# List-scheduler priorities across batches (finer start grain, per-batch lean) and the scratch buffer of the output-layer column step

A Trainium2 kernel in raw Bass, reviewed for correctness before it was run.

## The reference

~~~python
import numpy as np
import jax
import jax.numpy as jnp
def _softmax(x, axis=-1):
    return jax.nn.softmax(x, axis=axis)
def _gelu(x):
    return jax.nn.gelu(x, approximate=True)
def _silu(x):
    return jax.nn.silu(x)
def _sigmoid(x):
    return jax.nn.sigmoid(x)
def _layernorm(x, axis=-1, eps=1e-05):
    m = jnp.mean(x, axis=axis, keepdims=True)
    v = jnp.var(x, axis=axis, keepdims=True)
    return (x - m) / jnp.sqrt(v + eps)
def _scatter_add(tgt, idx, src, axis=0):
    return tgt.at[idx].add(src)
def _segment_sum(src, seg, n):
    return jax.ops.segment_sum(src, seg, n)
kernel_name = 'mk_adj_preln_d4_adj_r2_b0b21a'
def setup_inputs(seed: int=0):
    np.random.seed(seed)
    _w = jnp.asarray
    def _rec_inputs():
        import jax
        import jax.numpy as jnp
        _gk = jax.random.key(seed)
        x = -0.000929 + 1 * jax.random.normal(jax.random.fold_in(_gk, 1), (32, 256, 256), jnp.float32)
        _a = jax.random.bernoulli(jax.random.fold_in(_gk, 2), 0.0625, (256, 256))
        adj = _a.astype(jnp.int32)
        return (x, adj)
    x, adj = _rec_inputs()
    def _L0_gnn_setup():
        import jax, jax.numpy as jnp
        import numpy as np
        B, K, DIN, DOUT = (32, 64, 256, 256)
        key = jax.random.key(seed)
        k1, k2, k3, k4 = jax.random.split(key, 4)
        x = jax.random.normal(k1, (B, K, DIN), dtype=jnp.float32)
        adj = jax.random.randint(k2, (K, K), 0, 2, dtype=jnp.int32)
        W = jax.random.normal(k3, (DOUT, 2 * DIN), dtype=jnp.float32) * 0.02
        b = jax.random.normal(k4, (DOUT,), dtype=jnp.float32) * 0.02
        return {'x': x, 'adj': adj, 'W': W, 'b': b}
    _L0_gnn_all = _L0_gnn_setup()
    _L0_gnn_in = {k: v for k, v in _L0_gnn_all.items() if k in ('W', 'b')}
    del _L0_gnn_all
    def _L1_gnn_setup():
        import jax, jax.numpy as jnp
        import numpy as np
        B, N, D = (8, 1024, 256)
        NEG_SLOPE = 0.2
        key = jax.random.key(seed)
        k1, k2, k3, k4, k5 = jax.random.split(key, 5)
        x = jax.random.normal(k1, (B, N, D), dtype=jnp.float32)
        adj = jax.random.randint(k2, (N, N), 0, 2, dtype=jnp.int32)
        adj = jnp.maximum(adj, jnp.eye(N, dtype=jnp.int32))
        W = jax.random.normal(k3, (D, D), dtype=jnp.float32) * (1.0 / np.sqrt(D))
        a_src = jax.random.normal(k4, (D,), dtype=jnp.float32) * (1.0 / np.sqrt(D))
        a_dst = jax.random.normal(k5, (D,), dtype=jnp.float32) * (1.0 / np.sqrt(D))
        return {'x': x, 'adj': adj, 'W': W, 'a_src': a_src, 'a_dst': a_dst}
    _L1_gnn_all = _L1_gnn_setup()
    _L1_gnn_in = {k: v for k, v in _L1_gnn_all.items() if k in ('W', 'a_src', 'a_dst')}
    del _L1_gnn_all
    def _L2_gnn_setup():
        import jax, jax.numpy as jnp
        import numpy as np
        D_MODEL = 256
        NUM_HEADS = 8
        D_HEAD = D_MODEL // NUM_HEADS
        B, N = (4, 1024)
        key = jax.random.key(seed)
        ks = jax.random.split(key, 10)
        s = 1.0 / np.sqrt(D_MODEL)
        inp = {'h': jax.random.normal(ks[0], (B, N, D_MODEL), dtype=jnp.float32), 'adj': jax.random.randint(ks[1], (N, N), 0, 2, dtype=jnp.int32), 'Wq': jax.random.uniform(ks[2], (D_MODEL, D_MODEL), jnp.float32, -s, s), 'bq': jax.random.uniform(ks[3], (D_MODEL,), jnp.float32, -s, s), 'Wk': jax.random.uniform(ks[4], (D_MODEL, D_MODEL), jnp.float32, -s, s), 'bk': jax.random.uniform(ks[5], (D_MODEL,), jnp.float32, -s, s), 'Wv': jax.random.uniform(ks[6], (D_MODEL, D_MODEL), jnp.float32, -s, s), 'bv': jax.random.uniform(ks[7], (D_MODEL,), jnp.float32, -s, s), 'Wo': jax.random.uniform(ks[8], (D_MODEL, D_MODEL), jnp.float32, -s, s), 'bo': jax.random.uniform(ks[9], (D_MODEL,), jnp.float32, -s, s)}
        return inp
    _L2_gnn_all = _L2_gnn_setup()
    _L2_gnn_in = {k: v for k, v in _L2_gnn_all.items() if k in ('Wq', 'bq', 'Wk', 'bk', 'Wv', 'bv', 'Wo', 'bo')}
    del _L2_gnn_all
    def _L3_gnn_setup():
        import jax, jax.numpy as jnp
        import numpy as np
        LEAKY_ALPHA = 0.01
        NEG_INF = -1000000000.0
        LN_EPS = 1e-05
        def _gat_heads(x, adj, W, a):
            O = W.shape[-1]
            Wh = jnp.einsum('bnf,hfo->bhno', x, W)
            f1 = jnp.einsum('bhno,ho->bhn', Wh, a[:, :O])
            f2 = jnp.einsum('bhno,ho->bhn', Wh, a[:, O:])
            e = f1[:, :, :, None] + f2[:, :, None, :]
            e = jnp.where(e > 0, e, LEAKY_ALPHA * e)
            e = jnp.where(adj[None, None] > 0, e, NEG_INF)
            attn = jax.nn.softmax(e, axis=-1)
            return jnp.einsum('bhnm,bhmo->bhno', attn, Wh)
        key = jax.random.key(seed)
        ks = jax.random.split(key, 10)
        B, N, F_in, F_hid, H, F_out, D_ff = (8, 1024, 256, 256, 4, 256, 256)
        s = 0.05
        return {'enc_inputs': jax.random.normal(ks[0], (B, N, F_in), jnp.float32), 'adj': jax.random.randint(ks[1], (N, N), 0, 2, jnp.int32), 'W_heads': jax.random.normal(ks[2], (H, F_in, F_hid), jnp.float32) * s, 'a_heads': jax.random.normal(ks[3], (H, 2 * F_hid), jnp.float32) * s, 'W_out': jax.random.normal(ks[4], (H * F_hid, F_out), jnp.float32) * s, 'a_out': jax.random.normal(ks[5], (2 * F_out,), jnp.float32) * s, 'w1': jax.random.normal(ks[6], (F_out, D_ff), jnp.float32) * s, 'b1': jnp.zeros((D_ff,), jnp.float32), 'w2': jax.random.normal(ks[7], (D_ff, F_out), jnp.float32) * s, 'b2': jnp.zeros((F_out,), jnp.float32), 'ln_gamma': jnp.ones((F_out,), jnp.float32), 'ln_beta': jnp.zeros((F_out,), jnp.float32)}
    _L3_gnn_all = _L3_gnn_setup()
    _L3_gnn_in = {k: v for k, v in _L3_gnn_all.items() if k in ('W_heads', 'a_heads', 'W_out', 'a_out', 'w1', 'b1', 'w2', 'b2', 'ln_gamma', 'ln_beta')}
    del _L3_gnn_all
    return {'x': x, 'adj': adj, 'L0_gnn_W': _L0_gnn_in['W'], 'L0_gnn_b': _L0_gnn_in['b'], 'L1_gnn_W': _L1_gnn_in['W'], 'L1_gnn_a_src': _L1_gnn_in['a_src'], 'L1_gnn_a_dst': _L1_gnn_in['a_dst'], 'L2_gnn_Wq': _L2_gnn_in['Wq'], 'L2_gnn_bq': _L2_gnn_in['bq'], 'L2_gnn_Wk': _L2_gnn_in['Wk'], 'L2_gnn_bk': _L2_gnn_in['bk'], 'L2_gnn_Wv': _L2_gnn_in['Wv'], 'L2_gnn_bv': _L2_gnn_in['bv'], 'L2_gnn_Wo': _L2_gnn_in['Wo'], 'L2_gnn_bo': _L2_gnn_in['bo'], 'L3_gnn_W_heads': _L3_gnn_in['W_heads'], 'L3_gnn_a_heads': _L3_gnn_in['a_heads'], 'L3_gnn_W_out': _L3_gnn_in['W_out'], 'L3_gnn_a_out': _L3_gnn_in['a_out'], 'L3_gnn_w1': _L3_gnn_in['w1'], 'L3_gnn_b1': _L3_gnn_in['b1'], 'L3_gnn_w2': _L3_gnn_in['w2'], 'L3_gnn_b2': _L3_gnn_in['b2'], 'L3_gnn_ln_gamma': _L3_gnn_in['ln_gamma'], 'L3_gnn_ln_beta': _L3_gnn_in['ln_beta']}
def reference(x, adj, L0_gnn_W, L0_gnn_b, L1_gnn_W, L1_gnn_a_src, L1_gnn_a_dst, L2_gnn_Wq, L2_gnn_bq, L2_gnn_Wk, L2_gnn_bk, L2_gnn_Wv, L2_gnn_bv, L2_gnn_Wo, L2_gnn_bo, L3_gnn_W_heads, L3_gnn_a_heads, L3_gnn_W_out, L3_gnn_a_out, L3_gnn_w1, L3_gnn_b1, L3_gnn_w2, L3_gnn_b2, L3_gnn_ln_gamma, L3_gnn_ln_beta):
    import jax
    import jax.numpy as jnp
    def _L0_gnn_ref(x, adj, W, b):
        import jax, jax.numpy as jnp
        import numpy as np
        B, K, DIN, DOUT = (32, 64, 256, 256)
        Din = x.shape[-1]
        Wi, Wj = (W[:, :Din], W[:, Din:])
        mi = jnp.einsum('bkd,od->bko', x, Wi)
        mj = jnp.einsum('bkd,od->bko', x, Wj)
        a = adj.astype(x.dtype)
        deg = a.sum(axis=1)
        out = deg[None, :, None] * (mi + b) + jnp.einsum('ij,bjo->bio', a, mj)
        return out
    def _L1_gnn_ref(x, adj, W, a_src, a_dst):
        import jax, jax.numpy as jnp
        import numpy as np
        B, N, D = (8, 1024, 256)
        NEG_SLOPE = 0.2
        Wh = jnp.einsum('bnd,de->bne', x, W)
        e_src = jnp.einsum('bnd,d->bn', Wh, a_src)
        e_dst = jnp.einsum('bnd,d->bn', Wh, a_dst)
        logits = e_src[:, :, None] + e_dst[:, None, :]
        logits = jnp.where(logits >= 0, logits, NEG_SLOPE * logits)
        mask = (adj == 0)[None, :, :]
        logits = jnp.where(mask, -jnp.inf, logits)
        attn = jax.nn.softmax(logits, axis=-1)
        attn = jnp.nan_to_num(attn, nan=0.0)
        out = jnp.einsum('bnm,bmd->bnd', attn, Wh)
        return out
    def _L2_gnn_ref(h, adj, Wq, bq, Wk, bk, Wv, bv, Wo, bo):
        import jax, jax.numpy as jnp
        import numpy as np
        D_MODEL = 256
        NUM_HEADS = 8
        D_HEAD = D_MODEL // NUM_HEADS
        B, N = (4, 1024)
        b, n, _ = h.shape
        def split_heads(x):
            return x.reshape(b, n, NUM_HEADS, D_HEAD).transpose(0, 2, 1, 3)
        q = split_heads(h @ Wq.T + bq)
        k = split_heads(h @ Wk.T + bk)
        v = split_heads(h @ Wv.T + bv)
        scale = 1.0 / np.sqrt(D_HEAD)
        scores = jnp.einsum('bhqd,bhkd->bhqk', q, k) * scale
        mask = (adj == 0)[None, None, :, :]
        scores = jnp.where(mask, -jnp.inf, scores)
        attn = jax.nn.softmax(scores, axis=-1)
        out = jnp.einsum('bhqk,bhkd->bhqd', attn, v)
        out = out.transpose(0, 2, 1, 3).reshape(b, n, D_MODEL)
        return out @ Wo.T + bo
    def _L3_gnn_ref(enc_inputs, adj, W_heads, a_heads, W_out, a_out, w1, b1, w2, b2, ln_gamma, ln_beta):
        import jax, jax.numpy as jnp
        import numpy as np
        LEAKY_ALPHA = 0.01
        NEG_INF = -1000000000.0
        LN_EPS = 1e-05
        def _gat_heads(x, adj, W, a):
            O = W.shape[-1]
            Wh = jnp.einsum('bnf,hfo->bhno', x, W)
            f1 = jnp.einsum('bhno,ho->bhn', Wh, a[:, :O])
            f2 = jnp.einsum('bhno,ho->bhn', Wh, a[:, O:])
            e = f1[:, :, :, None] + f2[:, :, None, :]
            e = jnp.where(e > 0, e, LEAKY_ALPHA * e)
            e = jnp.where(adj[None, None] > 0, e, NEG_INF)
            attn = jax.nn.softmax(e, axis=-1)
            return jnp.einsum('bhnm,bhmo->bhno', attn, Wh)
        B, N, _ = enc_inputs.shape
        h = jax.nn.elu(_gat_heads(enc_inputs, adj, W_heads, a_heads))
        h = jnp.transpose(h, (0, 2, 1, 3)).reshape(B, N, -1)
        out = _gat_heads(h, adj, W_out[None], a_out[None])[:, 0]
        out = jax.nn.elu(out)
        ffn = jnp.maximum(out @ w1 + b1, 0.0) @ w2 + b2
        y = ffn + out
        mu = jnp.mean(y, axis=-1, keepdims=True)
        var = jnp.var(y, axis=-1, keepdims=True)
        return (y - mu) / jnp.sqrt(var + LN_EPS) * ln_gamma + ln_beta
    h = jnp.maximum(_layernorm(x, axis=-1), 0.0)
    x = x + _L0_gnn_ref(h, adj, L0_gnn_W, L0_gnn_b)
    h = jnp.maximum(_layernorm(x, axis=-1), 0.0)
    x = x + _L1_gnn_ref(h, adj, L1_gnn_W, L1_gnn_a_src, L1_gnn_a_dst)
    h = jnp.maximum(_layernorm(x, axis=-1), 0.0)
    x = x + _L2_gnn_ref(h, adj, L2_gnn_Wq, L2_gnn_bq, L2_gnn_Wk, L2_gnn_bk, L2_gnn_Wv, L2_gnn_bv, L2_gnn_Wo, L2_gnn_bo)
    h = jnp.maximum(_layernorm(x, axis=-1), 0.0)
    x = x + _L3_gnn_ref(h, adj, L3_gnn_W_heads, L3_gnn_a_heads, L3_gnn_W_out, L3_gnn_a_out, L3_gnn_w1, L3_gnn_b1, L3_gnn_w2, L3_gnn_b2, L3_gnn_ln_gamma, L3_gnn_ln_beta)
    return x
_drawn_inputs = setup_inputs
def setup_inputs(seed=0):
    import zlib
    import numpy as np
    out = dict(_drawn_inputs(seed))
    spreads = {'L3_gnn_b1': (0.0, 0.341),
     'L3_gnn_b2': (0.0, 0.1),
     'L3_gnn_ln_gamma': (1.0, 0.2),
     'L3_gnn_ln_beta': (0.0, 0.38)}
    factors = {'L1_gnn_a_src': 27.498,
     'L1_gnn_a_dst': 4.685,
     'L2_gnn_Wq': 8.0,
     'L2_gnn_bq': 64.0,
     'L2_gnn_Wk': 8.0,
     'L2_gnn_bk': 64.0,
     'L2_gnn_bv': 8.0,
     'L2_gnn_bo': 6.823,
     'L3_gnn_a_heads': 8.0,
     'L3_gnn_a_out': 8.0}
    for name, (base, spread) in spreads.items():
        noise = np.random.default_rng([zlib.crc32(name.encode()), seed]).standard_normal(out[name].shape)
        drawn = base * np.exp(spread * noise) if base else spread * noise
        out[name] = jnp.asarray(drawn.astype(out[name].dtype))
    for name, factor in factors.items():
        out[name] = (out[name] * factor).astype(out[name].dtype)
    return out
~~~

## The kernel before

This version passed the check below.

Parts that the change does not touch are left out, as marked.

~~~python
import concourse.bass as bass
from concourse import mybir
from contextlib import ExitStack
def adj_preln_kernel(nc, x, adj, adj_t, L0_W_t, L0_b, L1_W, L1_a_src, L1_a_dst,
                     Wq_t, bq, Wk_t, bk, Wv_t, bv, Wo_t, bo,
                     W_heads, a_heads, W_out, a_out, w1, b1, w2, b2, gamma, beta, out):
    F32, F32R = mybir.dt.float32, mybir.dt.float32r
    F16, BF16, I32 = mybir.dt.float16, mybir.dt.bfloat16, mybir.dt.int32
    ALU, ACT, AX = mybir.AluOpType, mybir.ActivationFunctionType, mybir.AxisListType
    B, N, D = x.shape
    P = 128
    C = N // P
    assert N == D == 2 * P
    HQ = 8
    DH = D // HQ
    HG = W_heads.shape[0]
    SCALE = float(DH) ** -0.5
    BIG = 1.0e30
    EPS = 1e-5
    SLOPE = [0.2] + [0.01] * (HG + 1)
    GOUT = HG + 1
    WC = D + 2
    VC = 3 * DH + 1
    BANK = 512
    PARTS = ((0, 0), (0, 1), (1, 0))
    XB, XI, PT = 4, 2, 2
    ctx = ExitStack()
    with ctx:
        def sb(name, shape, dt=F32):
            return ctx.enter_context(nc.sbuf_tensor(name, shape, dt))
        def sem(name):
            return ctx.enter_context(nc.semaphore(name))
# ... lines 33 to 55 left out
        b1_c = sb("b1_c", [P, C])
        aout_b = sb("aout_b", [P, 2, D])
        ident = sb("ident", [P, P])
        pow_half = sb("pow_half", [P, C])
# ... lines 60 to 76 left out
        whs = [sb(f"whs{k}", [P, 2, C, D], F32R) for k in range(HG)]
        tb3 = [sb(f"tb3{k}", [P, C, N]) for k in range(2)]
        ea3 = [sb(f"ea3{k}", [P, C, N]) for k in range(2)]
        eb3 = sb("eb3", [P, C, N])
        pT3 = [sb(f"pT3{k}", [P, 2, C, N], F32R) for k in range(PT)]
        rb = sb("rb", [P, C, N])
# ... lines 83 to 98 left out
        NORMS = range(5)
# ... lines 100 to 103 left out
        ps = ctx.enter_context(nc.psum_tensor("ps", [P, 8 * BANK], F32))
        BX1, BY1, BA, BB, BV, BJ, BX, BY = range(8)
        def bank(k):
            return ps[:, k * BANK:(k + 1) * BANK].rearrange("p (c n) -> p c n", c=2)
# ... lines 108 to 117 left out
        def tb(g):
            return tb1 if g == 0 else tb3[g % 2]
        def ea(g):
            return ea1 if g == 0 else ea3[g % 2]
        def eb(g):
            return eb1 if g == 0 else eb3
        def pT(g):
            return pT1 if g == 0 else pT3[g % PT]
# ... lines 126 to 130 left out
        loaded = [sem(f"loaded{k}") for k in range(XI)]
        lent = [t[:] for t in (lg[0], lg[1], pb[0], pb[1], cx, rb, fu, ea3[0], ea3[1], eb3, tb3[0], tb3[1], tb1, ea1, eb1)]
        adj_i, adjt_i, adj_f, adjt_f, linked = lent[-5:]
        NST = len(lent)
# ... lines 135 to 145 left out
        NU = len(units)
        avecs = [(L1_a_src, L1_a_dst)] + [(a_heads[h, 0:D], a_heads[h, D:2 * D]) for h in range(HG)]
        avec = [t[:] for t in xs[1:]]
        avec += [t.bitcast(F32).rearrange("p t c n -> p (t c n)").rearrange("p (k n) -> p k n", k=2) for t in pT16]
        assert len(avec) >= len(avecs) and NU <= 2 * NST
        stage = [lent[n % NST] for n in range(NU)]
        def bcast(v):
# ... lines 153 to 168 left out
        with nc.Block() as block:
            @block.sync
            def _(sp):
# ... lines 172 to 181 left out
                for n in range(4):
                    load(n)
                sp.dma_start(aout_b[:, 0, :], bcast(a_out[0:D])).then_inc(vectors_in, 16)
                sp.dma_start(aout_b[:, 1, :], bcast(a_out[D:2 * D])).then_inc(vectors_in, 16)
                for k, (a, b) in enumerate(avecs):
                    sp.dma_start(avec[k][:, 0, :], bcast(a)).then_inc(vectors_in, 16)
# ... lines 188 to 222 left out
            def _(dve):
                step = 0
                def chain(ins):
                    nonlocal step
                    step += 1
                    ins.then_inc(made, 1)
                    dve.wait_ge(made, step)
                dve.wait_ge(adj_in, 32)
                dve.tensor_copy(adjt_f, adjt_i.bitcast(I32))
# ... lines 232 to 263 left out
        TE, SC, VE, PO, SY = range(5)
        HOP = ((0.0, 0.2, 0.2, 0.2, 0.2), (0.22, 0.15, 0.15, 0.17, 0.2), (0.25, 0.13, 0.13, 0.16, 0.2),
# ... lines 266 to 268 left out
        def norm_chain(a, n, *src):
            a("stats", n, VE, 0.68, ago("rows", n) if n < 4 else ago("final"), *src)
            a("aggr", n, VE, 0.19, ("stats", n))
            a("var", n, VE, 0.11, ("aggr", n))
# ... lines 273 to 305 left out
        def elu_of(a, g):
            a("elu_relu", g, SC, 0.53, ("attend", g))
            a("elu_exp", g, SC, 0.54, ("elu_relu", g))
            a("elu", g, VE, 0.6, ("elu_exp", g), *((("hid_lo", g - 1),) if 1 < g < GOUT else ()),
              ago("final") if g == GOUT else None)
        def layers_0_1(a):
            a("load", 0, SY, 0.05, ago("rows", 0, XI), ago("x_deg", 0, XI))
# ... lines 313 to 355 left out
                a("smin", h, VE, 0.69, ("scores", h), ("s_exp", h - 2), ("v_r", 0))
                a("s_exp", h, SC, 0.8, ("smin", h), ("p_T", h - 2), ("v_c", 0))
                a("p_T", h, TE, 0.44, ("s_exp", h), ("pT16_lo", h - 1))
                a("pT16_hi", h, SC, 0.5, ("p_T", h), ("values", h - 2))
                a("pT16_lo", h, VE, 0.6, ("pT16_hi", h))
                a("values", h, TE, 0.37, ("pT16_lo", h), ("gather", h // 2 - 1) if h % 2 == 0 else ("values", h - 1))
                if h % 2:
                    a("gather", h // 2, VE, 0.6, ("values", h), ("normal", h // 2 - 1))
                    a("normal", h // 2, VE, 0.27, ("gather", h // 2))
            transposed(a, TR_CTX, ("normal", HQ // 2 - 1))
            product(a, "wo", 0, (("rows_hi", TR_CTX),), (("rows_lo", TR_CTX),))
            a("x3", 0, VE, 0.6, ("wo", 0), ("x_bo", 0))
        def layer_3(a):
            norm_chain(a, 3, ("x3", 0))
            a("rows", 3, VE, 0.65, ("inv_std", 3), *(ago("exps", C * HG + c) for c in range(C)))
            a("x_beta", 0, PO, 1.37, ("rows", 3))
            transposed(a, TR_HEADS, ("rows", 3), ago("rows_lo", TR_OUT))
            a("s_cols", 0, TE, 1.0, ("rows_lo", TR_HEADS))
            a("cols", 1, VE, 0.12, ("s_cols", 0))
            for g in range(1, HG + 1):
                a("spread", g, TE, 0.7, ("s_cols", 0), ("tmin", g - 1) if g > 1 else ago("elu", GOUT))
                a("wh", g, TE, 1.4, ("wh_lo", g - 1) if g > 1 else ("cols", 1))
                weights(a, g, tuple(("exps", C * (g - 2) + c) if g > 2 else ago("exps", C * (GOUT if g == 1 else HG) + c)
                                    for c in range(C)))
                softmax(a, g)
                attended(a, g, (("wh_lo", HG), ("probs_lo", g - 1)), (("elu", g - 1), ("tmin", HG)))
                elu_of(a, g)
                a("hid_hi", g, SC, 0.54, ("elu", g), ("join", g - 2) if g > 2 else ago("join", HG - 2 + g))
                a("hid_lo", g, *((VE, 0.7) if g == HG else (PO, 1.25)), ("hid_hi", g))
                product(a, "join", g, (("hid_hi", g), ago("y")), (("hid_lo", g),))
            g = GOUT
            a("cols", g, VE, 1.4, ("join", HG))
            a("spread", g, TE, 0.45, ("cols", g))
            weights(a, g, tuple(("exps", C * (g - 2) + c) for c in range(C)))
            softmax(a, g)
            attended(a, g, (("tmin", g),), (("elu", HG),))
            elu_of(a, g)
        def ffn(a):
            transposed(a, TR_OUT, ("elu", GOUT))
            a("out_b2", 0, PO, 1.37, ("rows_T", TR_OUT))
            product(a, "ffn1", 0, (("rows_hi", TR_OUT),), (("rows_lo", TR_OUT),))
            a("f1_full", 0, SC, 0.75, ("ffn1", 0))
            a("f1_hi", 0, SC, 0.54, ("f1_full", 0))
            a("f1_lo", 0, VE, 0.7, ("f1_hi", 0))
            product(a, "ffn2", 0, (("f1_hi", 0),), (("f1_lo", 0),))
            a("y", 0, VE, 0.6, ("ffn2", 0), ("out_b2", 0))
            norm_chain(a, 4, ("y", 0))
            a("y_gamma", 0, VE, 0.8, ("aggr", 4))
            a("final", 0, VE, 0.8, ("y_gamma", 0), ("inv_std", 4), ("x_beta", 0))
            a("store", 0, SY, 0.05, ("final", 0))
        def arrange():
            batches = []
            for u in range(B):
                names = {}
                def a(name, k, engine, cost, *after):
                    names[name, k] = dict(step=(name, k, u), engine=engine, cost=cost, rest=0.0, ready=0.0, then=[],
                                          after=[p for p in after if p] + [(name, k - 1), ago(name, k)])
                for layer in (layers_0_1, layer_2, layer_3, ffn):
                    layer(a)
                batches.append(names)
            todo = [st for names in batches for st in names.values()]
            for u, names in enumerate(batches):
                for st in names.values():
                    before = [names[p] for p in st["after"] if len(p) == 2 and p in names]
                    before += [batches[u - p[2]][p[:2]] for p in st["after"] if len(p) == 3 and u >= p[2]]
                    st["missing"] = len(before)
                    for p in before:
                        p["then"].append(st)
            def hop(p, st):
                return 0.0 if p["step"][0] == st["step"][0] else HOP[p["engine"]][st["engine"]]
            missing = {st["step"]: st["missing"] for st in todo}
            line = [st for st in todo if not st["missing"]]
            for st in line:
                for n in st["then"]:
                    missing[n["step"]] -= 1
                    if not missing[n["step"]]:
                        line.append(n)
            assert len(line) == len(todo)
            for st in reversed(line):
                st["rest"] = st["cost"] + max([n["rest"] + hop(st, n) for n in st["then"]], default=0.0)
            free, order = [0.0] * 5, []
            ready = [st for st in todo if not st["missing"]]
            while ready:
                start, st = min(((max(free[st["engine"]], st["ready"]), st) for st in ready),
                                key=lambda of: (round(of[0] / GRAIN), -of[1]["rest"]))
                free[st["engine"]] = start + st["cost"]
                order.append(st["step"])
                ready.remove(st)
                if st["step"][0]=="final" and st["step"][2]%6==1: print("FINAL",st["step"],start)
                for n in st["then"]:
                    n["ready"] = max(n["ready"], start + st["cost"] + hop(st, n))
                    n["missing"] -= 1
                    if not n["missing"]:
                        ready.append(n)
            assert len(order) == len(todo)
            return order
        GRAIN = 0.4
        def of(u, k, n):
            return u * n + k + 1
        TR_CTX, TR_HEADS, TR_OUT = 3, 4, 5
        def row_of(n):
            return TR_HEADS if n == 3 else n
        def rows_bank(t):
            return (BX1, BX1, BA, BB, BX, BX)[t]
        def rows_src(t):
            return (tb1, tb1, cx, cx, tb3[0], fu5)[t]
        def rows_parts(t):
            return (hT1, hT1, hT2, hT2, hT3, hT5)[t]
        LN_TR = (0, 1, 2, TR_HEADS)
        def head(g, u):
            return u + 1 if g == 0 else of(u, g - 1, GOUT)
        def head_chunk(g, c, u):
            return C * (head(g, u) - 1) + c + 1
        def each(name, n):
            return [sem(f"{name}{k}") for k in range(n)]
        def gat(name):
            pair = each(name, 2)
            return lambda g: pair[min(g, 1)]
        rows_ready, rows_T, rows_hi, rows_lo = (each(n, 6) for n in ("rows_ready", "rows_T", "rows_hi", "rows_lo"))
        var_ready, rstd_ready = each("var_ready", 5), each("rstd_ready", 5)
        deg_ready, bo_ready, beta_ready = sem("deg_ready"), sem("bo_ready"), sem("beta_ready")
        mj_done, mi_done, mj_hi, mj_lo, amj_done = (sem(n) for n in ("mj_done", "mi_done", "mj_hi", "mj_lo", "amj_done"))
        x_own, x2_done, x3_done, x_final = sem("x_own"), sem("x2_done"), sem("x3_done"), sem("x_final")
        wh_done, cols_ready, wh_hi, wh_lo = gat("wh_done"), gat("cols_ready"), gat("wh_hi"), gat("wh_lo")
        s_cols_done, s_cols_ready = sem("s_cols_done"), sem("s_cols_ready")
        dbc_done, tmin_done, bias_ready, exp_done = gat("dbc_done"), gat("tmin_done"), gat("bias_ready"), gat("exp_done")
        larger_done, sum_ready, prob_ready = gat("larger_done"), sem("sum_ready"), sem("prob_ready")
        pT_done, pT_hi, pT_lo, pv_done = gat("pT_done"), gat("pT_hi"), gat("pT_lo"), gat("pv_done")
        elu_relu, elu_exp, elu_done = sem("elu_relu"), sem("elu_exp"), sem("elu_done")
        hid_hi, hid_lo, joined = sem("hid_hi"), sem("hid_lo"), sem("joined")
        v_done, q_done, k_done = sem("v_done"), sem("q_done"), sem("k_done")
        q_full, q_hi, q_lo = sem("q_full"), sem("q_hi"), sem("q_lo")
        k_full, k_hi, k_lo = sem("k_full"), sem("k_hi"), sem("k_lo")
        v_full, v_a, v_r, v_b, v_c = (sem(n) for n in ("v_full", "v_a", "v_r", "v_b", "v_c"))
        s_done, min_ready, p_done, p_turned = (sem(n) for n in ("s_done", "min_ready", "p_done", "p_turned"))
        pT16_hi, pT16_lo, o_done, o_used = (sem(n) for n in ("pT16_hi", "pT16_lo", "o_done", "o_used"))
        wo_done = sem("wo_done")
        f1_done, f1_full, f1_hi, f1_lo, f2_done = (sem(n) for n in ("f1_done", "f1_full", "f1_hi", "f1_lo", "f2_done"))
        ob_ready, y_done = sem("ob_ready"), sem("y_done")
        vstep = sem("vstep")
        def batch(t, b):
            return t[b].rearrange("(c p) d -> p c d", p=P)
        def run_steps(block, order):
            @block.sync
            def _(sp):
                def load(_, u):
                    if u >= XI:
                        sp.wait_ge(rows_ready[0], u - XI + 1)
                        sp.wait_ge(deg_ready, u - XI + 1)
                        sp.dma_start(xin[u % XI][:], batch(x, u)).then_inc(loaded[u % XI], 16)
                def store(_, u):
                    sp.wait_ge(x_final, u + 1)
                    sp.dma_start(batch(out, u), xs[u % XB][:]).then_inc(stored[u % XB], 16)
                program = dict(load=load, store=store)
                for name, k, u in order:
                    if name in program:
                        program[name](k, u)
                for k in range(XB):
                    sp.wait_ge(stored[k], 16 * (B // XB))
            @block.gpsimd
            def _(pool):
                def inverse_std(n, u):
                    pool.wait_ge(var_ready[n], u + 1)
                    pool.tensor_tensor(rstd[n][:], ve[n][:], pow_half[:], ALU.pow).then_inc(rstd_ready[n], 1)
                def x_deg(_, u):
                    if u >= XI:
                        pool.wait_ge(loaded[u % XI], 16 * (u // XI))
                    if u >= XB:
                        pool.wait_ge(stored[u % XB], 16 * (u // XB))
                    pool.tensor_tensor(xs[u % XB][:], xin[u % XI][:], degb[:], ALU.add).then_inc(deg_ready, 1)
                def scale(g, u):
                    if g >= GOUT:
                        return
                    pool.wait_ge(sum_ready, head(g, u))
                    for c in range(C):
                        last = pool.tensor_scalar(ea(g)[:, c, :], ea(g)[:, c, :], rs[g][:, c:c + 1], 1.0,
                                                  ALU.mult, ALU.mult)
# ... lines 533 to 566 left out
            def _(act):
                def high_of_rows(t, u):
                    act.wait_ge(rows_T[t], u + 1)
                    if t == 0 and u:
                        act.wait_ge(wh_done(0), u)
                    act.activation(rows_parts(t)[:, 0], bank(rows_bank(t)),
# ... lines 573 to 576 left out
                def high_of_weights(g, u):
# ... lines 578 to 581 left out
                    else:
                        act.wait_ge(cols_ready(g), u + 1)
                    if 1 <= g <= HG and u:
                        act.wait_ge(pv_done(g), head(GOUT if g == 1 else g, u - 1))
                    if g == GOUT:
                        act.wait_ge(pv_done(1), head(1, u))
                    src = wh1_banks()[:, :, 0:D] if g == 0 else bank(BX if g < GOUT else BJ)
                    act.activation(wh_parts(g)[:, 0], src, ACT.Copy).then_inc(wh_hi(g), 1)
                def exps(k, u):
# ... lines 591 to 594 left out
                    elif u:
                        act.wait_ge(larger_done(g), head_chunk(g and GOUT, c, u - 1))
                    if g > 2:
                        act.wait_ge(pT_done(g), head(g - 2, u))
# ... lines 599 to 610 left out
                def high_of_attention(g, u):
                    act.wait_ge(pT_done(g), head(g, u))
                    if g > PT:
                        act.wait_ge(pv_done(g), head(g - PT, u))
                    elif g % PT == HG % PT and g and u:
                        act.wait_ge(f2_done, u)
                    act.activation(pT(g)[:, 0], bank(probs_bank(g)), ACT.Copy).then_inc(pT_hi(g), 1)
# ... lines 618 to 660 left out
                def whole_ffn(_, u):
                    act.wait_ge(f1_done, u + 1)
                    for c in range(C):
                        act.activation(rb5[:, c, :], bank(BJ)[:, c, :], ACT.Relu,
                                       bias=b1_c[:, c:c + 1]).then_inc(f1_full, 1)
                def high_of_ffn(_, u):
# ... lines 667 to 677 left out
            def _(pe):
                LEFT_FRESH = {False: ((0, 0), (0, 1)), True: ((1, 0),), None: PARTS}
                RIGHT_FRESH = {False: ((0, 0), (1, 0)), True: ((0, 1),), None: PARTS}
                def product(dst, lhs, rhs, terms, passes, low, opens=True, closes=True):
                    n = 0
                    for t in range(terms):
                        for a, b in passes[low]:
                            n += 1
                            last = pe.matmul(dst, lhs(a, t), rhs(b, t), start=(not low and opens and n == 1),
                                             stop=(low is not False and closes
                                                   and n == terms * len(passes[low])))
                    return last
                def blk(k):
# ... lines 691 to 817 left out
                def join_head(g, u, low):
                    if not low:
                        pe.wait_ge(hid_hi, of(u, g - 1, HG))
                        if g == 1 and u:
                            pe.wait_ge(y_done, u)
                    else:
                        pe.wait_ge(hid_lo, of(u, g - 1, HG))
                    for c in range(C):
                        opens, closes = one_bank(c, low)
                        last = product(bank(BJ)[:, c, :], lambda a, t: hid[g % 2][:, a, t, blk(c)],
                                       lambda b, t: wout[:, b, C * (g - 1) + t, :], C, LEFT_FRESH, low,
                                       opens and g == 1, closes and g == HG)
                    if low:
                        last.then_inc(joined, 1)
# ... lines 832 to 888 left out
                def ffn_in(_, u, low):
                    if not low:
                        pe.wait_ge(rows_hi[TR_OUT], u + 1)
                        columns_from(BJ, hT5, wf1, low)
                    else:
                        pe.wait_ge(rows_lo[TR_OUT], u + 1)
                        columns_from(BJ, hT5, wf1, low).then_inc(f1_done, 1)
                def ffn_out(_, u, low):
                    if not low:
                        pe.wait_ge(f1_hi, u + 1)
                        rows_from(BJ, f1p, wf2, low)
                    else:
                        pe.wait_ge(f1_lo, u + 1)
                        rows_from(BJ, f1p, wf2, low).then_inc(f2_done, 1)
                program = dict(rows_T=transpose_rows, mi=layer0_own, amj=layer0_sum, wh_first=first_weights,
                               s_cols=source_columns, probs_T=transpose_attention, k=key, scores=scores,
# ... lines 905 to 921 left out
            def _(dve):
# ... lines 923 to 933 left out
                def stats_of(n, u):
                    if n == 0 and u >= XI:
                        dve.wait_ge(loaded[u % XI], 16 * (u // XI))
                    if n == 1:
# ... lines 938 to 940 left out
                    if u:
                        dve.wait_ge(rows_ready[row_of(n)] if n < 4 else x_final, u)
                    for c in range(C):
                        last = dve.bn_stats(stats[n][:, c, :], norm_src(n, u)[:, c, :])
                    mark(last, ("stats", n))
                def aggregate(n, u):
                    after(("stats", n))
                    for c in range(C):
                        last = dve.bn_aggr(mv[n][:, c, :], stats[n][:, c, :])
                    mark(last, ("aggr", n))
                def variance(n, u):
                    after(("aggr", n))
                    dve.tensor_scalar(ve[n][:], mv[n][:, :, 1], EPS, None, ALU.add).then_inc(var_ready[n], 1)
                def norm_rows(n, u):
                    t = row_of(n)
                    dve.wait_ge(rstd_ready[n], u + 1)
                    if u:
                        if n == 0:
                            dve.wait_ge(exp_done(0), C * u)
                        elif n == 2:
                            dve.wait_ge(rows_T[TR_CTX], u)
                        elif n == 3:
                            dve.wait_ge(exp_done(1), head_chunk(HG, C - 1, u - 1))
                    for c in range(C):
                        last = dve.tensor_scalar(rows_src(t)[:, c, :], norm_src(n, u)[:, c, :], mv[n][:, c, 0:1],
                                                 rstd[n][:, c:c + 1], ALU.subtract, ALU.mult)
                    last.then_inc(rows_ready[t], 1)
                def low_of_rows(t, u):
                    dve.wait_ge(rows_hi[t], u + 1)
                    src = bank(rows_bank(t))
                    dst, hi = rows_parts(t)[:, 1], f(rows_parts(t)[:, 0])
                    if t in LN_TR:
                        ins = dve.scalar_tensor_tensor(out=dst, in0=src, scalar=0.0, in1=hi,
                                                       op0=ALU.max, op1=ALU.subtract)
                    else:
                        ins = dve.tensor_tensor(dst, src, hi, ALU.subtract)
                    ins.then_inc(rows_lo[t], 1)
                def low_of_mj(_, u):
                    dve.wait_ge(mj_hi, u + 1)
                    dve.tensor_tensor(wp1[:, 1], bank(BY1), f(wp1[:, 0]), ALU.subtract).then_inc(mj_lo, 1)
                def x_plus_own(_, u):
                    dve.wait_ge(mi_done, u + 1)
                    dve.wait_ge(deg_ready, u + 1)
                    xu = xs[u % XB]
                    for c in range(C):
                        last = dve.scalar_tensor_tensor(out=xu[:, c, :], in0=bank(BX1)[:, c, :], scalar=deg[:, c:c + 1],
                                                        in1=xu[:, c, :], op0=ALU.mult, op1=ALU.add)
                    last.then_inc(x_own, 1)
                def x_plus_neighbours(_, u):
                    dve.wait_ge(amj_done, u + 1)
                    dve.wait_ge(x_own, u + 1)
                    xu = xs[u % XB]
                    mark(dve.tensor_tensor(xu[:], xu[:], bank(BY1), ALU.add), ("x", u % XB))
                def x_plus_attention(_, u):
                    dve.wait_ge(pv_done(0), u + 1)
                    after(("x", u % XB))
                    after(("rs", 0))
                    xu = xs[u % XB]
                    for c in range(C):
                        last = dve.scalar_tensor_tensor(out=xu[:, c, :], in0=bank(BY1)[:, c, :], scalar=rs[0][:, c:c + 1],
                                                        in1=xu[:, c, :], op0=ALU.mult, op1=ALU.add)
                    last.then_inc(x2_done, 1)
                def x_plus_context(_, u):
                    dve.wait_ge(wo_done, u + 1)
                    dve.wait_ge(bo_ready, u + 1)
                    xu = xs[u % XB]
                    dve.tensor_tensor(xu[:], xu[:], bank(BA), ALU.add).then_inc(x3_done, 1)
                def source_and_target_columns(g, u):
                    if g == 0:
                        dve.wait_ge(wh_done(0), u + 1)
                        dve.tensor_copy(cols0[:], wh1_banks()[:, :, D]).then_inc(cols_ready(0), 1)
                    elif g == 1:
                        dve.wait_ge(s_cols_done, u + 1)
                        dve.tensor_copy(cols3[:], bank(BX)[:, 0, 0:C * HG].rearrange("p (c g) -> p c g", c=C))\
                            .then_inc(s_cols_ready, 1)
                    else:
                        dve.wait_ge(joined, of(u, HG - 1, HG))
                        for k in (1, 0):
                            for c in range(C):
                                last = dve.tensor_tensor_reduce(
                                    out=(tb3[0], eb3)[k][:, c, :], in0=bank(BJ)[:, c, :], in1=aout_b[:, k, :],
                                    scale=1.0 - 2.0 * k, scalar=0.0, op0=ALU.mult, op1=ALU.add,
                                    accum_out=colso[:, k, c:c + 1])
                        last.then_inc(cols_ready(g), 1)
                def low_of_weights(g, u):
                    dve.wait_ge(wh_hi(g), head(g, u))
                    src = wh1_banks()[:, :, 0:D] if g == 0 else bank(BX if g < GOUT else BJ)
                    dve.tensor_tensor(wh_parts(g)[:, 1], src, f(wh_parts(g)[:, 0]), ALU.subtract).then_inc(wh_lo(g), 1)
                def masked_minimum(g, u):
                    m = maskp if g == 0 else mask3p
                    dve.wait_ge(dbc_done(g), head(g, u))
                    if g > 2:
                        dve.wait_ge(exp_done(g), head_chunk(g - 2, C - 1, u))
                    elif g and u:
                        dve.wait_ge(exp_done(g), head_chunk(GOUT if g == 1 else HG, C - 1, u - 1))
                    src = bank(BY1)[:, 0, :] if g == 0 else bank(BY)[:, 0, :] if g < GOUT else bank(BX)[:, 0, :]
                    for c in range(C):
                        last = dve.tensor_tensor_reduce(
                            out=tb(g)[:, c, :], in0=src, in1=m[:, c, :], scale=1.0,
                            scalar=3.0e38, op0=ALU.add, op1=ALU.min, accum_out=dmin[g][:, c:c + 1])
                    last.then_inc(tmin_done(g), 1)
                def top_logit(g, u):
                    dve.wait_ge(tmin_done(g), head(g, u))
                    if 1 <= g <= HG:
                        dve.wait_ge(s_cols_ready, u + 1)
                    else:
                        dve.wait_ge(cols_ready(g), u + 1)
                    mark(dve.tensor_tensor(zz[g][:], source_cols(g), dmin[g][:], ALU.subtract), ("zz", g))
                def leaky_top(g, u):
                    after(("zz", g))
                    mark(dve.scalar_tensor_tensor(out=mm[g][:], in0=zz[g][:], scalar=SLOPE[g], in1=zz[g][:],
                                                  op0=ALU.mult, op1=ALU.max), ("mm", g))
                def exp_biases(g, u):
                    after(("mm", g))
                    dve.tensor_tensor(bias1[g][:], source_cols(g), mm[g][:], ALU.subtract)
                    dve.scalar_tensor_tensor(out=bias2[g][:], in0=source_cols(g), scalar=SLOPE[g], in1=mm[g][:],
                                             op0=ALU.mult, op1=ALU.subtract).then_inc(bias_ready(g), 1)
                def larger_branch(k, u):
                    g, c = k // C, k % C
                    dve.wait_ge(exp_done(g), head_chunk(g, c, u))
                    dve.scalar_tensor_tensor(out=ea(g)[:, c, :], in0=ea(g)[:, c, :], scalar=1.0,
                                             in1=eb(g)[:, c, :], op0=ALU.mult, op1=ALU.max,
                                             accum_out=psums[g][:, c:c + 1]).then_inc(larger_done(g), 1)
                def inverse_sums(g, u):
                    dve.wait_ge(larger_done(g), head_chunk(g, C - 1, u))
                    if g:
                        dve.reciprocal(rs[g][:], psums[g][:]).then_inc(sum_ready, 1)
                    else:
                        mark(dve.reciprocal(rs[0][:], psums[0][:]), ("rs", 0))
                        after(("rs", 0))
                        mark(dve.tensor_tensor(rs[0][:], rs[0][:], has[:], ALU.mult), ("rs", 0))
                def low_of_attention(g, u):
                    dve.wait_ge(pT_hi(g), head(g, u))
                    dve.tensor_tensor(pT(g)[:, 1], bank(probs_bank(g)), f(pT(g)[:, 0]), ALU.subtract)\
                        .then_inc(pT_lo(g), 1)
                def elu(g, u):
                    dve.wait_ge(elu_exp, head(g, u))
                    if 1 < g < GOUT:
                        dve.wait_ge(hid_lo, of(u, g - 2, HG))
                    dve.scalar_tensor_tensor(out=fu[:] if g < GOUT else fu5[:], in0=rb[:], scalar=-1.0,
                                             in1=bank(BY), op0=ALU.add, op1=ALU.max)\
                        .then_inc(elu_done if g < GOUT else rows_ready[TR_OUT], 1)
                def low_of_last_head(g, u):
                    if g < HG:
                        return
                    dve.wait_ge(hid_hi, of(u, g - 1, HG))
                    dve.tensor_tensor(hid[g % 2][:, 1], fu[:], f(hid[g % 2][:, 0]), ALU.subtract).then_inc(hid_lo, 1)
                def low_of_k(_, u):
                    dve.wait_ge(k_hi, u + 1)
                    dve.tensor_tensor(kp[:, 1], pb[1][:], f(kp[:, 0]), ALU.subtract).then_inc(k_lo, 1)
                def whole_q(_, u):
                    dve.wait_ge(q_done, u + 1)
                    for c in range(C):
                        last = dve.tensor_scalar(lg[1][:, c, :], bank(BB)[:, c, :], bq_c[:, c:c + 1], -SCALE,
                                                 ALU.add, ALU.mult)
                    last.then_inc(q_full, 1)
                def whole_v(_, u):
                    dve.wait_ge(v_done, u + 1)
                    for c in range(C):
                        last = dve.tensor_tensor(lg[0][:, c, :], bank(BV)[:, c, :], bv_b[:], ALU.add)
                    last.then_inc(v_full, 1)
# ... lines 1102 to 1142 left out
                def ffn_sum(_, u):
                    dve.wait_ge(f2_done, u + 1)
                    dve.wait_ge(ob_ready, u + 1)
                    dve.tensor_tensor(fu5[:], fu5[:], bank(BJ), ALU.add).then_inc(y_done, 1)
                def times_gamma(_, u):
                    after(("aggr", 4))
# ... lines 1149 to 1161 left out
                program = dict(stats=stats_of, aggr=aggregate, var=variance, rows=norm_rows, rows_lo=low_of_rows,
# ... lines 1163 to 1167 left out
                               pT16_lo=low_of_turned, gather=gather_values, normal=normalise, x3=x_plus_context,
                               f1_lo=low_of_ffn, y=ffn_sum, y_gamma=times_gamma, final=result)
                for name, k, u in order:
                    if name in program:
# ... lines 1172 to 1174 left out
def kernel(**inputs):
# ... lines 1176 to 1193 left out
    args = [nc.dram_tensor(k, a.shape, _mybir.dt.from_np(a.dtype), kind="ExternalInput").ap()
            for k, a in arrays.items()]
    out = nc.dram_tensor("out", g["x"].shape, _mybir.dt.float32, kind="ExternalOutput").ap()
# ... lines 1197 to 1200 left out
~~~

## The change

The kernel emits every engine's program from one list schedule over all 32 batches. The change adds `LEAN * u` to each step's remaining-path priority and compares start times on a finer grain, so that later batches are favoured more and the pipeline overlaps better. The output layer's column step discards its elementwise product, and half of that product moves from `tb3[0]` to `ea3[0]`, so that the next batch's normalised rows may sit in `tb3[0]` early. A leftover debugging print is removed.

~~~diff
--- before.py
+++ after.py
@@ -432,25 +432,26 @@
                         line.append(n)
             assert len(line) == len(todo)
             for st in reversed(line):
                 st["rest"] = st["cost"] + max([n["rest"] + hop(st, n) for n in st["then"]], default=0.0)
+            for st in todo:
+                st["rest"] += LEAN * st["step"][2]
             free, order = [0.0] * 5, []
             ready = [st for st in todo if not st["missing"]]
             while ready:
                 start, st = min(((max(free[st["engine"]], st["ready"]), st) for st in ready),
                                 key=lambda of: (round(of[0] / GRAIN), -of[1]["rest"]))
                 free[st["engine"]] = start + st["cost"]
                 order.append(st["step"])
                 ready.remove(st)
-                if st["step"][0]=="final" and st["step"][2]%6==1: print("FINAL",st["step"],start)
                 for n in st["then"]:
                     n["ready"] = max(n["ready"], start + st["cost"] + hop(st, n))
                     n["missing"] -= 1
                     if not n["missing"]:
                         ready.append(n)
             assert len(order) == len(todo)
             return order
-        GRAIN = 0.4
+        GRAIN, LEAN = 0.1, 15.0
         def of(u, k, n):
             return u * n + k + 1
         TR_CTX, TR_HEADS, TR_OUT = 3, 4, 5
         def row_of(n):
@@ -1017,9 +1018,9 @@
                         dve.wait_ge(joined, of(u, HG - 1, HG))
                         for k in (1, 0):
                             for c in range(C):
                                 last = dve.tensor_tensor_reduce(
-                                    out=(tb3[0], eb3)[k][:, c, :], in0=bank(BJ)[:, c, :], in1=aout_b[:, k, :],
+                                    out=(ea3[0], eb3)[k][:, c, :], in0=bank(BJ)[:, c, :], in1=aout_b[:, k, :],
                                     scale=1.0 - 2.0 * k, scalar=0.0, op0=ALU.mult, op1=ALU.add,
                                     accum_out=colso[:, k, c:c + 1])
                         last.then_inc(cols_ready(g), 1)
                 def low_of_weights(g, u):
~~~

## The check

The check is the build for the chip, then a run in the instruction-level simulator with its race detector on. The run must end, and the outputs must be finite and agree with the reference within bounds. The ways it can end:

A. it passes
B. a data race: two accesses to the same memory (SBUF, PSUM or DRAM) that nothing orders, a PSUM bank conflict among them
C. a semaphore race: a wait that different increments can meet, or an increment or clear that is not ordered with a wait and can change what the wait sees
D. deadlock or hang: instructions wait on each other for ever, whether the build finds the cycle, the simulator stops, or the run times out
E. NaN or inf turns up in an output or on the way
F. wrong values: finite, but they differ from the reference by more than the check allows
G. a read of memory that was never written or still holds another tile's data, or an access out of bounds
H. the build refuses the kernel: no space, an operand or instruction that the hardware rules do not allow, or a check of the builder such as low-precision accumulation
I. the chip stops the program with an error

## The review, before the run

The change has two parts: a scratch write that moves, and a new emission order for all five engines.

**Scratch write into `ea3[0]`.** HG is 4 and GOUT is 5, so heads 2 and 4 use `ea3[0]` and heads 1, 3 and 5 use `ea3[1]`.
- Before the write, head 4's `ea3[0]` is written by ACT (exps), DVE (larger) and Pool (`scale`), then read by the PE transpose. The column step waits `dve.wait_ge(joined, of(u, HG - 1, HG))`. Join 4 needs hid 4, elu 4, attend 4 and probs_T 4, so all four accesses are ordered before it.
- During the output head, GOUT uses `ea3[1]`, so nothing else touches `ea3[0]`.
- After the write, the next writer is ACT in exps of head 2, batch u+1. Before that, ACT waits `cols_ready(g)` in `high_of_weights` for GOUT, and this is signalled by the last of the four column instructions. It also waits `larger_done` for GOUT of batch u before head 1's exps. The write is therefore ordered.
- `eb3` is used as before. ACT's GOUT exps follow `bias_ready`, which DVE raises later.
- The shape `[P, C, N]` with N == D, and the dtype F32, are the same as for `tb3[0]`.

**Why `tb3[0]` had to go.** `rows_src(TR_HEADS)` is `tb3[0]`. The graph orders rows 3 of batch u+1 only after `ago("exps", C * HG + c)`, not after cols GOUT of batch u. A different order could put the rows first and let the scratch overwrite them. With `ea3[0]`, no user of `tb3[0]` in batch u remains after head 4's exps, because GOUT uses `tb3[1]`. Head 2's tmin in u+1 rewrites `tb3[0]` only after `dbc_done`, which follows the PE transpose.

**New order and deadlock.** `LEAN` changes only the selection key. A step still enters `ready` only when `missing` is zero, so the order stays topological. Deadlock needs a semaphore wait with no ancestor in the graph. Visible waits checked against the graph:
- `masked_minimum` on `exp_done` matches the tuples given to `weights`.
- `norm_rows` 3 matches the HG exps edge.
- join 1 on `y_done` matches `ago("y")`.
- elu on `hid_lo` matches `("hid_lo", g - 1)`.
- `high_of_weights` on the previous batch's `pv_done` follows through `ago("rows_lo", TR_OUT)`.
- load on `rows_ready` and `deg_ready` matches its two `ago` edges.

**Shared counters.** Heads 1 to 5 share one semaphore through `gat`. Head 1 of u+1 must not overtake head 5 of u. spread 1 has `ago("elu", GOUT)`, and wh 1 comes after `ago("rows_lo", TR_OUT)`, so counts stay in head order. `hid_lo` is raised by Pool and DVE. DVE raises head 4 only after elu 4 waited for the first three.

**PSUM.** In the visible code, layers 0 and 1 use BX1/BY1, layer 2 uses BA/BB and, for `whole_v`, BV, and layer 3 and the FFN use BJ/BX/BY. Deeper overlap between layer groups meets disjoint banks. Within BJ, ffn of u precedes join 1 of u+1. BX is serialised by `rows_lo` of TR_OUT.

**xs reuse.** `x_deg` waits `stored[u % XB]` at 16 * (u // XB), so further lean cannot overwrite an unstored batch.

**Numerics and build.** The arithmetic and the order inside each step are unchanged. `LEAN` is bound beside `GRAIN`, where the earlier closure already found it. The instruction count is the same.

**Least trust.** ACT's `act.wait_ge(f2_done, u)` for head 2 needs an `ffn2` edge in omitted graph lines. Without one, ACT could be told to wait before issuing `f1_hi`. Even then, four `wh` steps of 1.4 precede probs_T, so the FFN would probably come first. Second is elu GOUT writing `fu5` after the previous `final`, which the shown code orders only by DVE program order through `ago("final")`.

Chances: A 0.85, B 0.05, C 0.01, D 0.04, E 0.005, F 0.03, G 0.005, H 0.005, I 0.005.

Forecast: A

## The result

The version passed the check. It also gave the right result on a Trainium2 chip.

## An earlier try

An earlier version of this change failed with a data race:

~~~text
RaceCondition: Single-core race (core 0)
WRITE(tb30) without proper synchronization with prior op WRITE(tb30) which is DVE instruction #423, but this WRITE is only synchronized with DVE instructions through #420.
Prior Instruction I-29945 : DVE TensorScalarPtr wait:S[exp_done1]>=8 out=[dt.float32@tb30_set:[[512, 128], [1, 256]]] in=[dt.float32@xs1_set:[[512, 128], [1, 256]], dt.float32@mv3_set:[[4, 128], [1, 1]], dt.float32@rstd3_set:[[2, 128], [1, 1]]] op0=AluOpType.subtract reverse0=False op1=AluOpType.mult reverse1=False apply_transpose=False is_tensor_scalar_addr=False is_scalar_tensor_tensor=False is_tensor_tensor_scan=False negate_second_output=False 
Current Instruction I-29950 : DVE TENSOR_TENSOR_REDUCE out=[dt.float32@tb30_set:[[512, 128], [1, 256]], dt.float32@colso_set:[[4, 128], [1, 1]]] in=[dt.float32@ps_set+2560:[[4096, 128], [1, 256]], dt.float32@aout_b_set:[[512, 128], [1, 256]], 0, 1] isa_opcode=174 verify=True op_name=TENSOR_TENSOR_REDUCE rd1_en=True subdim=0 shape=CustomDveShape.TTSS imm2=0.0 row=1 perf_max=0 stateful=False 
~~~

From that version to this one:

~~~diff
--- before.py
+++ after.py
@@ -1013,19 +1013,19 @@
                     elif g == 1:
                         dve.wait_ge(s_cols_done, u + 1)
                         dve.tensor_copy(cols3[:], bank(BX)[:, 0, 0:C * HG].rearrange("p (c g) -> p c g", c=C))\
                             .then_inc(s_cols_ready, 1)
                     else:
                         dve.wait_ge(joined, of(u, HG - 1, HG))
                         for k in (1, 0):
                             for c in range(C):
                                 last = dve.tensor_tensor_reduce(
-                                    out=(tb3[0], eb3)[k][:, c, :], in0=bank(BJ)[:, c, :], in1=aout_b[:, k, :],
+                                    out=(ea3[0], eb3)[k][:, c, :], in0=bank(BJ)[:, c, :], in1=aout_b[:, k, :],
                                     scale=1.0 - 2.0 * k, scalar=0.0, op0=ALU.mult, op1=ALU.add,
                                     accum_out=colso[:, k, c:c + 1])
                         last.then_inc(cols_ready(g), 1)
                 def low_of_weights(g, u):
                     dve.wait_ge(wh_hi(g), head(g, u))
                     src = wh1_banks()[:, :, 0:D] if g == 0 else bank(BX if g < GOUT else BJ)
                     dve.tensor_tensor(wh_parts(g)[:, 1], src, f(wh_parts(g)[:, 0]), ALU.subtract).then_inc(wh_lo(g), 1)
                 def masked_minimum(g, u):
                     m = maskp if g == 0 else mask3p
~~~

## Which parts matter

Each of these was run through the same check:

- the change without its part at lines 436 to 436 (from `free, order = [0.0] * 5, []`) of the kernel before: passed the check
- the change without its part at lines 444 to 444 (from `if st["step"][0]=="final" and st["step"][2]%6==1: print("FINAL",st["st`) of the kernel before: passed the check

## Why

The change re-orders five engine programs and moves one discarded product. The earlier try kept the new order, left the product in `tb3[0]`, and failed with a data race. The only difference from that try to this version is `(ea3[0], eb3)[k]` in place of `(tb3[0], eb3)[k]`.

**What the race was.** The prior instruction is a subtract-and-multiply on `xs1` into `tb30`, with `wait:S[exp_done1]>=8`. That is `norm_rows` for n = 3. Its wait is `head_chunk(HG, C - 1, u - 1)`, and for u = 1 this is 2 * (4 - 1) + 1 + 1 = 8. So these are the rows of batch 1.

The current instruction reads `ps_set+2560`, which is bank 5 * 512, or BJ, together with `aout_b`. It is the k = 0, c = 0 instruction of the output head's column step. It must belong to an earlier batch, batch 0, because batch 1's own column step follows its rows through join 4.

**Why the graph allowed it.** Against the previous batch's heads, rows 3 carries only `*(ago("exps", C * HG + c) for c in range(C))`, the last reads of `tb3[0]` by head 4. No printed edge joins it to the previous batch's `cols` step, although that step also wrote `tb3[0]`. The old order passed; the new one put the rows first.

The damage would probably have gone beyond the report. The transpose of those rows has `ago("rows_lo", TR_OUT)` in the graph, which comes after the previous batch's column step. The scratch would then have overwritten rows not yet read. This is inferred, not run.

**Why `ea3[0]` holds.** Heads 2 and 4 use `ea3[0]`; head 5 uses `ea3[g % 2]` = `ea3[1]`.
- Before the scratch write: `dve.wait_ge(joined, of(u, HG - 1, HG))` waits for 4u + 4. Join 4 lies after head 4's exps, larger, scale and transpose.
- After it: `last.then_inc(cols_ready(g), 1)` sits on the last of the four products. Head 5 needs that signal, and the next batch's head 1 exps wait `larger_done` for GOUT. Head 2's exps, the next writer of `ea3[0]`, follow head 1's through the `(name, k - 1)` chain.

The new user of `ea3[0]` is thus ordered on both sides by waits that already existed. In the printed steps `tb3[0]` is left to the rows and to heads 2 and 4, which the graph's edges do cover.

**Deadlock.** `LEAN` enters only `rest`, which serves as a selection key. A step still becomes ready only at `n["missing"]` zero, so the order stays topological. A semaphore wait without a matching edge could still hang, and part of the graph and of the ACT code is left out. The passing run closes this for the order actually produced.

**Reuse of `xs`.** Favouring later batches cannot overrun the four slots. Pool waits `pool.wait_ge(stored[u % XB], 16 * (u // XB))`, so batch 4 waits 16 on slot 0.

**What the part runs settle.** Without the `LEAN` addition, the rest of the change passed. With the print kept, it passed. Neither part is needed for correctness.

**Not settled.** No run kept `tb3[0]` with `GRAIN` alone or with `LEAN` alone, so which of the two moved rows 3 ahead is unknown. Besides the full change, the runs shown cover `GRAIN` 0.4 without `LEAN`, in the kernel before, and `GRAIN` 0.1 without `LEAN`, in the part run; other values may give other orders and have no run shown.

## On a chip

The simulator's pass says nothing about whether the schedule's cost figures match the chip. The Trainium skill's page "VectorE: DVE Perf Modes" reports that consecutive Vector instructions without a semaphore can read stale data. That is a read after a write; the page does not measure a write after a write, the pair in the race message, so same-engine order alone is not shown to be safe for such a reuse. This version did give the right result on a Trainium2 chip; the version with `tb3[0]` has no chip run shown.

## The review in hindsight

The forecast was right, and one step decided it: "The graph orders rows 3 of batch u+1 only after `ago("exps", C * HG + c)`, not after cols GOUT of batch u." From this the review concluded that a new order could put the rows before the scratch write. The earlier try failed in just that way, on `tb30`, between a rows instruction and a column product. The review also closed the new buffer on both sides, with `joined` before it and `cols_ready` and `larger_done` after it.

Two doubts were left open. For head 2's `act.wait_ge(f2_done, u)` it argued that "the FFN would probably come first", which weighs costs and is not an ordering. For `fu5` it stopped at "only by DVE program order through `ago("final")`", and the earlier try's message shows that the detector does not take DVE program order alone as synchronisation between two writes. Lines that bear on both are left out, and only the run closed them.

## What to carry to other kernels

When a list scheduler's priorities change, treat every missing dependency edge as live: an order that passed before says nothing about the next one. List each buffer's users, including throwaway outputs of reductions, and check that the graph has a path, and the emitted code a wait or an explicit drain, for every conflicting pair across batches that involves a Vector, Scalar or GpSimd instruction. A discarded product still writes memory, so place it where existing waits bound it on both sides. The detector also asks for a wait or an explicit drain between two DVE instructions that write the same bytes, as with the pair in the race message here. Such a wait alone would not have mended the earlier try: by the graph, the scratch would still have landed on rows not yet read.
